# A change to a kernel

A Trainium2 kernel in raw Bass. Each change is traced through the code before it is run; then its result is given, and at the end why.

## The inputs

The reference program's inputs, by name, type and shape:

~~~text
x: float32 [32, 64, 1024]
itok_B_78_3631: int32 [32]
itok_B_0_23: int32 [32]
L0_cond_log_dt: float32 [64]
L0_cond_C: float32 [64, 64, 2]
L0_cond_log_A_real: float32 [64, 64]
L0_cond_A_imag: float32 [64, 64]
L0_cond_D: float32 [64]
L1_cond_W: float32 [1024, 1024]
L1_cond_b: float32 [1024]
L1_cond_lora_As: float32 [32, 1024, 16]
L1_cond_lora_Bs: float32 [32, 16, 1024]
~~~

## The kernel

This version passes the check below. Parts that the changes do not touch are left out, as marked.

~~~python
from contextlib import ExitStack
import concourse.bass as bass
from concourse import mybir
ALU = mybir.AluOpType
ACT = mybir.ActivationFunctionType
AX_X = mybir.AxisListType.X
F32 = mybir.dt.float32
F32R = mybir.dt.float32r
I32 = mybir.dt.int32
P = 128
B, H, L = 32, 64, 1024
N = 64
Q = 128
ND = L // Q
G = 8
NG = H // G
R = 16
SLOTS = 32
NT = B // 2
WARM = 16
PI = 3.141592653589793
TWO_PI = 6.2831850
ROUND = 12582912.0
LOG2E = 1.4426950408889634
LN2_HI = 0.693359375
LN2_LO = -2.12194440e-4
NJ = Q + 1
MA, MB = 8, 16
C_J, C_EYE, C_REV, C_M2, C_OFF, C_OFFX, C_LPOS, C_EXP, C_BM, C_SEL, C_END = (
    0, 129, 257, 385, 449, 450, 451, 459, 483, 611, 613)
def constants():
    import numpy as np
    c = np.zeros((P, C_END), np.float32)
    p = np.arange(P)
    c[:, C_J:C_J + NJ] = Q - np.arange(NJ)
    c[:, C_EYE:C_EYE + P] = np.eye(P)
    c[:, C_REV:C_REV + P] = np.eye(P)[::-1]
    c[:, C_M2:C_M2 + N] = (p[:, None] % N == np.arange(N)[None, :])
    c[:, C_OFF] = np.where(p < N, 0.25, 0.5)
    c[:, C_OFFX] = np.where(p < N, 0.0, 0.5)
    c[:, C_LPOS:C_LPOS + ND] = p[:, None] + Q * np.arange(ND)[None, :]
    c[:, C_EXP:C_EXP + MB] = MB - np.arange(MB)
    c[:, C_EXP + MB:C_EXP + MB + MA] = MB * (MA - 1 - np.arange(MA))
    c[:2 * R, C_BM:C_BM + P] = 2.0 * (p[:2 * R, None] // R == np.arange(P)[None, :] // H)
    c[3 * 32, C_SEL] = 1.0
    c[3 * 32 + 1, C_SEL] = -1.0
    c[3 * 32 + 1, C_SEL + 1] = 1.0
    return c
def conv_then_lora(nc, xT, xB, par, dvec, lens, slots, wT, bias2, loraA, loraB, consts, out):
    kpad = nc.dram_tensor("kpad", [2, G, 2 * Q], F32, kind="Internal").ap()
    with ExitStack() as ctx:
        def sb(name, shape, dt=F32, stack=ctx):
            return stack.enter_context(nc.sbuf_tensor(name, shape, dt))
        def sem(name):
            return ctx.enter_context(nc.semaphore(name))
        x = sb("x", [P, H, ND * B])
        w_hi = sb("w_hi", [P, ND, L], F32R)
        before = ExitStack()
        w_raw = sb("w_raw", [P, ND, L], stack=before)
        before.close()
        w_lo = sb("w_lo", [P, ND, L], F32R)
        cst = sb("cst", [P, C_END])
        slot_ids = sb("slot_ids", [1, B], I32)
        credit = sb("credit", [1, 8])
        mask = sb("mask", [P, ND, B])
        one = ExitStack()
        modes = sb("modes", [P, H + G, MB + MA], stack=one)
        mag = sb("mag", [P, G, NJ], stack=one)
        turn = sb("turn", [P, G, NJ], stack=one)
        phase = sb("phase", [P, G, NJ], stack=one)
        exps_rev = sb("exps_rev", [P, G, NJ], stack=one)
        vin = sb("vin", [P, G, P], stack=one)
        rot = sb("rot", [P, G, 2, N], stack=one)
        hank = sb("hank", [P, G, Q], stack=one)
        exps, toep, st = [], [], []
        for u in range(2):
            exps.append(sb(f"exps{u}", [P, G, Q], stack=one))
            toep.append(sb(f"toep{u}", [P, G, Q], stack=one))
            st.append(sb(f"st{u}", [P, G, ND - 1, B], stack=one))
        sa = sb("sa", [P, G, B], stack=one)
        sx = sb("sx", [P, G, B], stack=one)
        prm = exps[1][:].rearrange("p g j -> p (g j)")[:, 0:5 * H].rearrange("p (k h) -> p k h", k=5)
        freq = sb("freq", [P, H + G], stack=one)
        lam_own = sb("lam_own", [P, H], stack=one)
        lam_cross = sb("lam_cross", [P, H], stack=one)
        coef = sb("coef", [P, H + G, 2], stack=one)
        len_sb = sb("len_sb", [P, B], I32, stack=one)
        d_sb = sb("d_sb", [G, NG], stack=one)
        kcol = sb("kcol", [P, G], stack=one)
        krow = sb("krow", [G, Q], stack=one)
        zero = hank[0:2 * G, 0, :]
        one.close()
        two = ExitStack()
        KB = 3 * 32 + 2
        a_raw = [sb(f"a_raw{u}", [P, 2, P], stack=two) for u in range(2)]
        b_raw = [sb(f"b_raw{u}", [2 * R, L], stack=two) for u in range(2)]
        xt = [sb(f"xt{u}", [P, ND, 2, H], stack=two) for u in range(2)]
# ... lines 98 to 111 left out
        psU = ctx.enter_context(nc.psum_tensor("psU", [P, G, 256], F32))
        psY = ctx.enter_context(nc.psum_tensor("psY", [P, 2, 512], F32))
        psV = ctx.enter_context(nc.psum_tensor("psV", [P, 2, 512], F32))
        in_par = sem("in_par")
        in_small = sem("in_small")
        in_x = [sem(f"in_x{u}") for u in range(2)]
        in_w = sem("in_w")
        zeros_made = sem("zeros_made")
        zeros_stored = sem("zeros_stored")
        k_stored = sem("k_stored")
        hankel_in = sem("hankel_in")
        flipped = sem("flipped")
        toep_ready = sem("toep_ready")
        dve_step = sem("dve_step")
        rates_ready = sem("rates_ready")
        act_param = sem("act_param")
        freq_ready = sem("freq_ready")
        lam_args = sem("lam_args")
        lam_ready = sem("lam_ready")
# ... lines 131 to 136 left out
        mag_ready = sem("mag_ready")
# ... lines 138 to 140 left out
        fwd_ready = sem("fwd_ready")
        v_made = sem("v_made")
        v_ready = sem("v_ready")
# ... lines 144 to 146 left out
        krow_ready = sem("krow_ready")
# ... lines 148 to 152 left out
        y_ready = sem("y_ready")
# ... lines 154 to 177 left out
        STEPS = 5 * (ND - 2)
        HELPED = ND - 2
        CG = 4
        HS = CG + 4
        EARLY = H - G
        YQ = G // 2
        def scan_base(q):
            return 0 if isinstance(q, int) and q == 0 else q * STEPS - HELPED
        def scan_end(q):
            return scan_base(q) + STEPS - (HELPED if isinstance(q, int) and q in (0, NG - 1) else 0)
        def wait_layer1(eng):
            eng.wait_ge(y_taken, 2 + NG * YQ)
        def fraction(eng, q):
            eng.wait_ge(whole_ready, q + 1)
            eng.tensor_tensor(phase[:], turn[:], phase[:], ALU.subtract).then_inc(frac_ready, 1)
        def powers(eng, q, half):
            eng.wait_ge(sin_ready, q + 1)
            eng.wait_ge(mag_ready, q + 2)
            if not (isinstance(q, int) and q == 0):
                eng.wait_ge(v_made, q * 2 - 2 + half + 1)
                eng.wait_ge(fwd_ready, q * 2 - 2 + half + 1)
            rows = slice(4 * half, 4 * half + 4)
            eng.tensor_tensor(exps_rev[:, rows, :], phase[:, rows, :], mag[:, rows, :],
                              ALU.mult).then_inc(exps_ready, 1)
        def rotation(eng, q):
            if not (isinstance(q, int) and q == 0):
                eng.wait_ge(v_made, q * 2)
            else:
                eng.wait_ge(coef_ready, 4)
            eng.tensor_tensor(rot[:].rearrange("p c a n -> p (c a) n"),
                               cst[:, C_M2:C_M2 + N].unsqueeze(1).to_broadcast([P, 2 * G, N]),
                               coef[:, bass.ds(q * G, G), :].rearrange("p c a -> p (c a)").unsqueeze(2)
                               .to_broadcast([P, 2 * G, N]), ALU.mult).then_inc(rot_ready, 1)
        block = ctx.enter_context(nc.Block())
        @block.sync
        def _(sp):
            def load_x(g, u):
                sp.dma_start(x[:, bass.ds(g * G, G), :], xT[:, bass.ds(g * G, G), :]).then_inc(in_x[u], 16)
            def load_w(g):
                sp.dma_start(w_raw[:, bass.ds(g, 1), :], wT[:, bass.ds(g, 1), :]).then_inc(in_w, 16)
            def hankel(q, u, first=False):
                sp.wait_ge(krow_ready, q * 2 + 2)
                sp.dma_start(kpad[u, :, Q:2 * Q], krow[:]).then_inc(k_stored, 16)
                sp.wait_ge(k_stored, q * 16 + 16)
                if not first:
                    sp.wait_ge(flipped, q * 2)
                src = bass.AP(tensor=kpad.tensor, offset=u * G * 2 * Q + 1, ap=[[1, P], [2 * Q, G], [1, Q]])
                sp.dma_start(hank[:], src).then_inc(hankel_in, 16)
            sp.dma_start(prm, par).then_inc(in_par, 16)
            sp.dma_start(len_sb[:], lens).then_inc(in_small, 16)
            sp.dma_start(d_sb[:], dvec).then_inc(in_small, 16)
            sp.dma_start(slot_ids[:], slots).then_inc(in_small, 16)
            load_x(0, 0)
            sp.wait_ge(zeros_made, 1)
            sp.dma_start(kpad[:, :, 0:Q].rearrange("u c q -> (u c) q"), zero).then_inc(zeros_stored, 16)
            load_x(1, 1)
            load_w(0)
            sp.wait_ge(zeros_stored, 16)
            hankel(0, 0, first=True)
            def group(g, u, i, more_x=True):
                if more_x:
                    sp.wait_ge(in_x[u], i * 16 + 16)
                    load_x(g + 2, u)
                sp.wait_ge(in_w, g * 16 + 16)
                load_w(g + 1)
                hankel(g + 1, 1 - u)
            with sp.Fori(0, 3) as i:
                for u in range(2):
                    group(i * 2 + u, u, i)
            group(6, 0, 3, more_x=False)
            def load_xt(t, u):
                sp.dma_start(xt[u][:].rearrange("p d b h -> p (d b h)"), xB[bass.ds(t * P, P), :]).then_inc(in_xt[u], 16)
            def load_ab(t, u):
                for k in range(2):
                    s = sp.value_load(slot_ids[0:1, bass.ds(t * 2 + k, 1)], min_val=0, max_val=SLOTS - 1)
                    sp.dma_start(a_raw[u][:, k, :],
                                 loraA[bass.ds(s, 1)].rearrange("s p f -> (s p) f")).then_inc(in_a[u], 16)
                    sp.dma_start(b_raw[u][R * k:R * k + R, :],
                                 loraB[bass.ds(s, 1)].rearrange("s r f -> (s r) f")).then_inc(in_b[u], 16)
            sp.wait_ge(mag_ready, NG + 2)
            sp.wait_ge(sin_ready, NG + 1)
            for u in range(2):
                load_xt(u, u)
                load_ab(u, u)
            sp.wait_ge(rot_ready, NG + 1)
            sp.wait_ge(u_ready, 2 * NG)
            sp.wait_ge(kcol_ready, NG)
            sp.dma_start(bias[3 * 32:KB, :], bias2).then_inc(in_bias, 16)
            def tile(t, u, last=False):
                if not last:
                    sp.wait_ge(a_ready, t + 1)
                    sp.wait_ge(b_ready, t + 1)
                    load_ab(t + 2, u)
                    sp.wait_ge(h_ready, t + 1)
                    load_xt(t + 2, u)
                for half in range(2):
                    sp.wait_ge(out_taken, t * 2 + 4 + half + 1)
                    cols = slice(512 * half, 512 * half + 512)
                    sp.dma_start(out[bass.ds(t * P, P), cols], res[u][:, cols]).then_inc(out_stored[u], 16)
# ... lines 277 to 279 left out
            for u in range(2):
                tile(NT - 2 + u, u, last=True)
            for u in range(2):
                sp.wait_ge(out_stored[u], 32 * (NT // 2 + 1))
        @block.tensor
        def _(pe):
            def make_v(q):
                pe.wait_ge(rot_ready, q + 1)
                for half in range(2):
                    pe.wait_ge(exps_ready, q * 2 + half + 1)
                    if not isinstance(q, int):
                        pe.wait_ge(toep_ready, q * 2 - 2 + half + 1)
                    elif q == 1:
                        pe.wait_ge(v_ready, half + 1)
                        if half == 0:
                            pe.wait_ge(krow_ready, 2)
                    for k in range(4):
                        c = 4 * half + k
                        mm = pe.matmul(psV[:, half, k * P:(k + 1) * P], exps_rev[:, c, 1:NJ],
                                       rot[:, c, :, :].rearrange("p a n -> p (a n)"), start=True, stop=True)
                    mm.then_inc(v_made, 1)
            def inject(q, u, i):
                pe.wait_ge(in_x[u], i * 16 + 16)
                for half in range(2):
                    pe.wait_ge(v_ready, q * 2 + half + 1)
                    if not (isinstance(q, int) and q == 0):
                        pe.wait_ge(u_copied, q * 2 - 2 + half + 1)
                    for k in range(4):
                        c = 4 * half + k
                        mm = pe.matmul(psU[:, c, 0:(ND - 1) * B], vin[:, c, :],
                                       x[:, bass.ds(q * G + c, 1), 0:(ND - 1) * B].rearrange("p a f -> p (a f)"),
                                       start=True, stop=True)
                    mm.then_inc(u_ready, 1)
            def turn_k(q):
                pe.wait_ge(kcol_ready, q + 1)
                if isinstance(q, int) and q == 1:
                    pe.wait_ge(toep_ready, 1)
                pe.matmul(psV[0:G, 0, 0:Q], kcol[:], cst[:, C_REV:C_REV + Q],
                          start=True, stop=True).then_inc(k_turned, 1)
            def flip(q):
                pe.wait_ge(hankel_in, q * 16 + 16)
                for half in range(2):
                    if isinstance(q, int) and q == 0:
                        pe.wait_ge(v_ready, 2 + half + 1)
                    pe.matmul(psV[:, half, :], cst[:, C_REV:C_REV + Q],
                              hank[:, 4 * half:4 * half + 4, :].rearrange("p c j -> p (c j)"),
                              start=True, stop=True).then_inc(flipped, 1)
            def outputs(g, u):
                for r in range(YQ):
                    pe.wait_ge(y_taken, g * YQ + r + 1)
                    for k in range(2):
                        c = 2 * r + k
                        if c % 4 == 0:
                            pe.wait_ge(toep_ready, g * 2 + c // 4 + 1)
                        pe.matmul(psY[:, r % 2, k * 256:(k + 1) * 256], toep[u][:, c, :],
                                  x[:, bass.ds(g * G + c, 1), :].rearrange("p a f -> p (a f)"),
                                  start=True, stop=False)
                        if c % 4 == 0:
                            pe.wait_ge(fwd_ready, g * 2 + c // 4 + 1)
                        if c == 0:
                            pe.wait_ge(scan_step, scan_end(g))
                        mm = pe.matmul(psY[:, r % 2, k * 256 + B:(k + 1) * 256], exps[u][:, c, :],
                                       st[u][:, c, :, :].rearrange("p d b -> p (d b)"), start=False, stop=True)
                    mm.then_inc(y_ready, 1)
            pe.wait_ge(in_small, 64)
            pe.wait_ge(lam_args, 1)
            for _ in range(WARM):
                pe.matmul(psV[:, 0, 0:256], cst[:, C_EYE:C_EYE + P], cst[:, 0:256], start=True, stop=True)
            make_v(0)
            inject(0, 0, 0)
            turn_k(0)
            make_v(1)
            inject(1, 1, 0)
            flip(0)
            turn_k(1)
            with pe.Fori(0, 3) as i:
                for u in range(2):
                    g = i * 2 + u
                    outputs(g, u)
                    flip(g + 1)
                    make_v(g + 2)
                    inject(g + 2, u, i + 1)
                    turn_k(g + 2)
            outputs(6, 0)
            flip(7)
            outputs(7, 1)
            def tile(t, u):
                acc = psU[:, 4 * u:4 * u + 4, :].rearrange("p a f -> p (a f)")
                pe.wait_ge(xs_lo_ready, t + 1)
                pe.wait_ge(a_ready, t + 1)
                for c in range(ND):
                    k = c % CG
                    mm = pe.matmul(psY[32 * k:32 * k + 2 * R, u, 0:P], a_f[u][:, c, :],
                                   xt[u][:, c, :, :].rearrange("p b h -> p (b h)"),
                                   start=(c < CG), stop=(c >= ND - CG))
                mm.then_inc(h_ready, 1)
                pe.wait_ge(w_lo_ready, NG)
                pe.wait_ge(out_taken, t * 2 + 2)
                for half in range(2):
                    cols = slice(512 * half, 512 * half + 512)
                    for c in range(ND):
                        for v, w in ((xs_hi, w_hi), (xs_hi, w_lo), (xs_lo, w_hi)):
                            pe.matmul(acc[:, cols], v[u][:, c, :], w[:, c, cols],
                                      start=(c == 0 and w is w_hi and v is xs_hi), stop=False)
                    if half == 0:
                        pe.wait_ge(h_step, t * HS + HS)
                        pe.wait_ge(b_ready, t + 1)
                    pe.matmul(acc[:, cols], h_stk[u][:, :], b_stk[u][:, cols],
                              start=False, stop=True).then_inc(out_ready, 1)
            with pe.Fori(0, NT // 2) as i:
                for u in range(2):
                    tile(i * 2 + u, u)
        @block.scalar
        def _(act):
            def turns(q, part=range(G)):
                if isinstance(q, int) and q == 0:
                    act.wait_ge(in_small, 64)
                    act.wait_ge(freq_ready, 2)
                else:
                    act.wait_ge(frac_ready, q)
                for c in part:
                    a = act.activation(turn[:, c, :], cst[:, C_J:C_J + NJ], ACT.Identity,
                                       bias=cst[:, C_OFF:C_OFF + 1], scale=freq[:, bass.ds(q * G + c, 1)])
                if c == G - 1:
                    a.then_inc(turn_ready, 1)
            def sines(q):
                act.wait_ge(frac_ready, q + 1)
                act.activation(phase[:], phase[:], ACT.Sin, scale=TWO_PI).then_inc(sin_ready, 1)
            def forward(q, u):
                for half in range(2):
                    act.wait_ge(exps_ready, q * 2 + half + 1)
                    if half == 0 and not isinstance(q, int):
                        act.wait_ge(y_ready, q * YQ - YQ)
                    rows = slice(4 * half, 4 * half + 4)
                    act.activation(exps[u][:, rows, :], exps_rev[:, rows, Q - 1::-1],
                                   ACT.Copy).then_inc(fwd_ready, 1)
            def copy_v(q):
                for half in range(2):
                    act.wait_ge(v_made, q * 2 + half + 1)
                    if not (isinstance(q, int) and q == 0):
                        act.wait_ge(u_ready, q * 2 - 2 + half + 1)
                        act.wait_ge(kcol_ready, q)
                    act.activation(vin[:, 4 * half:4 * half + 4, :].rearrange("p c s -> p (c s)"),
                                   psV[:, half, :], ACT.Copy).then_inc(v_ready, 1)
            def copy_u(q, u):
                for half in range(2):
                    act.wait_ge(u_ready, q * 2 + half + 1)
                    if half == 0 and not isinstance(q, int):
                        act.wait_ge(y_ready, q * YQ - YQ)
                    rows = slice(4 * half, 4 * half + 4)
                    act.activation(st[u][:, rows, :, :].rearrange("p c d b -> p c (d b)"),
                                   psU[:, rows, 0:(ND - 1) * B], ACT.Copy).then_inc(u_copied, 1)
            def k_rows(q):
                act.wait_ge(k_turned, q + 1)
                if not (isinstance(q, int) and q == 0):
                    act.wait_ge(k_stored, q * 16)
                act.activation(krow[:, 1:Q], psV[0:G, 0, 1:Q], ACT.Copy).then_inc(krow_ready, 1)
                act.activation(krow[:, 0:1], psV[0:G, 0, 0:1], ACT.Identity,
                               bias=d_sb[:, bass.ds(q, 1)]).then_inc(krow_ready, 1)
            def copy_toep(q, u, half):
                act.wait_ge(flipped, q * 2 + half + 1)
                if half == 0 and not (isinstance(q, int) and q < 2):
                    act.wait_ge(y_ready, q * YQ - YQ)
                act.activation(toep[u][:, 4 * half:4 * half + 4, :].rearrange("p c j -> p (c j)"),
                               psV[:, half, :], ACT.Copy).then_inc(toep_ready, 1)
            def split_w(g):
                act.wait_ge(w_eye, g + 1)
                act.activation(w_hi[:, bass.ds(g, 1), :], w_raw[:, bass.ds(g, 1), :],
                               ACT.Copy).then_inc(w_hi_ready, 1)
            def take_y(g, r):
                act.wait_ge(y_ready, g * YQ + r + 1)
                act.activation(x[:, bass.ds(g * G + 2 * r, 2), :],
                               psY[:, r % 2, :].rearrange("p (a f) -> p a f", a=2), ACT.Copy).then_inc(y_taken, 1)
            act.dma_start(cst[:], consts).then_inc(in_small, 16)
            tmp = st[1][:].rearrange("p g d b -> p (g d b)")
            act.wait_ge(rates_ready, 2)
# ... lines 456 to 461 left out
            act.activation(tmp[:, 8 * H:12 * H], tmp[:, 8 * H:12 * H], ACT.Sin, scale=TWO_PI).then_inc(act_param, 1)
            sines(0)
            turns(1)
            forward(0, 0)
            copy_v(0)
            sines(1)
            copy_u(0, 0)
            k_rows(0)
            sines(2)
            forward(1, 1)
            copy_v(1)
            copy_u(1, 1)
            for half in range(2):
                copy_toep(0, 0, half)
            with act.Fori(0, 3) as i:
                for u in range(2):
                    g = i * 2 + u
                    k_rows(g + 1)
                    split_w(g)
                    turns(g + 3, range(0, 1))
                    take_y(g, 0)
                    turns(g + 3, range(1, 4))
                    take_y(g, 1)
                    turns(g + 3, range(4, 7))
                    take_y(g, 2)
                    turns(g + 3, range(7, 8))
                    take_y(g, 3)
                    for half in range(2):
                        copy_toep(g + 1, 1 - u, half)
                    copy_v(g + 2)
                    sines(g + 3)
                    forward(g + 2, u)
                    copy_u(g + 2, u)
            k_rows(7)
            split_w(6)
            for r in range(YQ):
                take_y(6, r)
            for half in range(2):
                copy_toep(7, 1, half)
            split_w(7)
            take_y(7, 0)
            def split_x(t, u):
                act.wait_ge(out_ready, t * 2 + 2)
                act.wait_ge(x1_ready, t)
                act.activation(xs_hi[u][:].rearrange("p d f -> p (d f)"),
                               xt[u][:].rearrange("p d b h -> p (d b h)"), ACT.Copy).then_inc(xs_hi_ready, 1)
            def gather_a(t, u, i):
                act.wait_ge(in_a[u], i * 32 + 32)
                act.activation(a_f[u][:].rearrange("p c (k r) -> p c k r", k=2),
                               a_raw[u][:].rearrange("p k (c r) -> p c k r", r=R), ACT.Copy).then_inc(a_ready, 1)
            def take(t, u, i):
                for half in range(2):
                    act.wait_ge(out_ready, t * 2 + 4 + half + 1)
                    if half == 0:
                        act.wait_ge(out_stored[u], i * 32 + 32)
                    act.activation(res[u][:, 512 * half:512 * half + 512],
                                   psU[:, 4 * u + 2 * half:4 * u + 2 * half + 2, :].rearrange("p a f -> p (a f)"),
                                   ACT.Copy).then_inc(out_taken, 1)
            def split_first(rows, count):
                act.wait_ge(x1_first, count)
                act.activation(xs_hi[0][:].rearrange("p d (b h) -> p d b h", b=2)[:, :, :, rows],
                               xt[0][:, :, :, rows], ACT.Copy).then_inc(first_hi, 1)
            gather_a(0, 0, 0)
            take_y(7, 1)
# ... lines 526 to 540 left out
        def _(dve):
            count = [0]
            def step(ins):
                mark(ins)
                dve.wait_ge(dve_step, count[0])
            def mark(ins):
                count[0] += 1
                ins.then_inc(dve_step, 1)
            tmp = st[1][:].rearrange("p g d b -> p (g d b)")
            def col(k, n=1):
                return tmp[:, k * H:(k + n) * H]
            def whole(q):
                dve.wait_ge(turn_ready, q + 1)
                if not (isinstance(q, int) and q == 0):
                    dve.wait_ge(exps_ready, q * 2)
                dve.tensor_scalar(phase[:], turn[:], ROUND, -ROUND, ALU.add, ALU.add).then_inc(whole_ready, 1)
            def sum_k(q):
                dve.wait_ge(v_ready, q * 2 + 2)
                if not (isinstance(q, int) and q == 0):
                    dve.wait_ge(k_turned, q)
                dve.tensor_reduce(kcol[:], vin[:, :, 0:N], AX_X, ALU.add).then_inc(kcol_ready, 1)
            def scan(q, u, fillers, helped=False):
                base = scan_base(q)
                size = 4 if helped else 5
                fillers = list(fillers)
                def fill():
                    piece = fillers.pop(0) if fillers else None
                    if piece:
                        piece[0](*piece[1:])
                s = st[u]
                own = lam_own[:, bass.ds(q * G, G)].unsqueeze(2).to_broadcast([P, G, B])
                cross = lam_cross[:, bass.ds(q * G, G)].unsqueeze(2).to_broadcast([P, G, B])
                dve.wait_ge(u_copied, q * 2 + 2)
                if not (isinstance(q, int) and q == 0):
                    dve.wait_ge(scan_step, base)
                for d in range(1, ND - 1):
                    done = base + size * (d - 1)
                    if d > 1:
                        fill()
                        dve.wait_ge(scan_step, done)
                    dve.tensor_tensor(sa[:], s[:, :, d - 1, :], own, ALU.mult).then_inc(scan_step, 1)
                    dve.tensor_tensor(sx[0:N], s[N:P, :, d - 1, :], cross[N:P], ALU.mult).then_inc(scan_step, 1)
                    if not helped:
                        dve.tensor_tensor(sx[N:P], s[0:N, :, d - 1, :], cross[0:N], ALU.mult).then_inc(scan_step, 1)
                    dve.wait_ge(scan_step, done + 1)
                    dve.tensor_tensor(s[:, :, d, :], s[:, :, d, :], sa[:], ALU.add).then_inc(scan_step, 1)
                    fill()
                    dve.wait_ge(scan_step, done + size - 1)
                    if helped:
                        dve.wait_ge(crossed, (HELPED if q else 0) + d)
                    dve.tensor_tensor(s[:, :, d, :], s[:, :, d, :], sx[:], ALU.add).then_inc(scan_step, 1)
                while fillers:
                    fill()
            dt, ea, decay, theta, tanh, eq = (col(k) for k in range(6))
            are, args = col(6), col(8, 4)
            cr, ci, aim = prm[:, 3, :], prm[:, 4, :], prm[:, 2, :]
            dve.memset(zero, 0.0).then_inc(zeros_made, 1)
            dve.memset(mag[:, :, Q:NJ], 1.0).then_inc(mag_ready, 1)
            mark(dve.memset(modes[:, H:H + G, :], 0.0))
            mark(dve.memset(coef[:, H:H + G, :], 0.0))
            step(dve.memset(freq[:, H:H + G], 0.0))
            logs = prm[:, 0:2, :].rearrange("p k h -> p (k h)")
            k2, r2, q2_, p2 = col(12, 2), col(14, 2), col(16, 2), col(18, 2)
            dve.wait_ge(in_par, 16)
# ... lines 605 to 616 left out
            dve.wait_ge(rates_ready, 2)
            dve.tensor_scalar(freq[:, 0:H], theta, 1.0 / (2 * PI), None, ALU.mult).then_inc(freq_ready, 1)
            dve.tensor_scalar(are, ea, -1.0, None, ALU.mult).then_inc(freq_ready, 1)
            dve.wait_ge(in_small, 64)
            jm = cst[:, C_EXP:C_EXP + MA + MB].unsqueeze(1).to_broadcast([P, H, MA + MB])
# ... lines 622 to 630 left out
            step(dve.tensor_tensor(args[:, 0:3 * H], args[:, 0:3 * H], wh, ALU.subtract))
            dve.tensor_scalar(args[:, 3 * H:4 * H], args[:, 2 * H:3 * H], 0.5, None, ALU.mult).then_inc(lam_args, 1)
            om, em1 = col(15), col(16)
            dve.wait_ge(act_param, 1)
# ... lines 635 to 670 left out
            powers(dve, 1, 1)
            sum_k(0)
            whole(2)
            fraction(dve, 2)
            dve.wait_ge(lam_ready, 2)
            scan(0, 0, [None, None, None, None, None, (sum_k, 1)], helped=True)
            with dve.Fori(0, 3) as i:
                for u in range(2):
                    g = i * 2 + u
                    scan(g + 1, 1 - u, [None] * 5 + [(whole, g + 3)])
                    sum_k(g + 2)
            scan(7, 1, [], helped=True)
            def x1_early(rows, n, taken):
                dve.wait_ge(y_taken, taken)
                z = x[:].rearrange("p h (d b) -> p d b h", b=B)[:, :, 0:2, rows]
                m = mask[:, :, 0:2].unsqueeze(3).to_broadcast([P, ND, 2, rows.stop - rows.start])
                dve.tensor_tensor(zt[:, :, :, rows], z, m, ALU.mult).then_inc(first_masked, 1)
                dve.wait_ge(in_xt[0], 16)
                dve.wait_ge(first_masked, n)
                dve.tensor_tensor(xt[0][:, :, :, rows], xt[0][:, :, :, rows], zt[:, :, :, rows],
                                  ALU.add).then_inc(x1_first, 1)
            def low_early(rows, n, last=False):
                dve.wait_ge(first_hi, n)
                ins = dve.tensor_tensor(xs_lo[0][:].rearrange("p d (b h) -> p d b h", b=2)[:, :, :, rows],
                                        xt[0][:, :, :, rows],
                                        xs_hi[0][:].bitcast(F32).rearrange("p d (b h) -> p d b h", b=2)[:, :, :, rows],
                                        ALU.subtract)
                if last:
                    ins.then_inc(xs_lo_ready, 1)
            def make_x1(t, u, i):
                z = x[:].rearrange("p h (d b) -> p d b h", b=B)[:, :, bass.ds(t * 2, 2), :]
                m = mask[:, :, bass.ds(t * 2, 2)].unsqueeze(3).to_broadcast([P, ND, 2, H])
                dve.tensor_tensor(zt[:], z, m, ALU.mult).then_inc(z_masked, 1)
                dve.wait_ge(in_xt[u], i * 16 + 16)
                dve.wait_ge(z_masked, t)
                dve.tensor_tensor(xt[u][:].rearrange("p d b h -> p (d b h)"),
                                  xt[u][:].rearrange("p d b h -> p (d b h)"),
                                  zt[:].rearrange("p d b h -> p (d b h)"), ALU.add).then_inc(x1_ready, 1)
            def low_x(t, u):
                dve.wait_ge(xs_hi_ready, t)
                dve.tensor_tensor(xs_lo[u][:].rearrange("p d f -> p (d f)"),
                                  xt[u][:].rearrange("p d b h -> p (d b h)"),
                                  xs_hi[u][:].rearrange("p d f -> p (d f)").bitcast(F32),
                                  ALU.subtract).then_inc(xs_lo_ready, 1)
            def stack_b(t, u, i):
                dve.wait_ge(in_b[u], i * 32 + 32)
                dve.wait_ge(out_ready, t * 2 + 2)
                dve.tensor_copy(b_stk[u][0:32, :], b_raw[u][:]).then_inc(b_hi_ready, 1)
                dve.tensor_copy(b_stk[u][32:64, :], b_raw[u][:]).then_inc(b_hi_ready, 1)
                dve.wait_ge(b_hi_ready, t * 2 + 2)
                dve.tensor_tensor(b_stk[u][64:96, :], b_raw[u][:], b_stk[u][0:32, :].bitcast(F32),
                                  ALU.subtract).then_inc(b_ready, 1)
            def stack_h(t, u):
# ... lines 724 to 735 left out
                dve.tensor_tensor(h_stk[u][32:64, :], h_f32[:], h_stk[u][0:32, :].bitcast(F32),
                                  ALU.subtract).then_inc(h_step, 1)
            x1_early(slice(0, EARLY), 1, 2 + (NG - 1) * YQ)
            for u in range(2):
                mark(dve.memset(h_stk[u][3 * 32:KB, :].bitcast(F32), 1.0))
            dve.wait_ge(in_bias, 16)
            rows = slice(3 * 32, KB)
            hi = b_stk[0][rows, :]
            dve.wait_ge(flipped, 2 * NG)
            step(dve.tensor_copy(hi, bias[rows, :]))
            step(dve.tensor_scalar(bias_t[rows, :], hi.bitcast(F32), cst[rows, C_SEL:C_SEL + 1], None, ALU.mult))
            step(dve.scalar_tensor_tensor(hi, bias[rows, :], cst[rows, C_SEL + 1:C_SEL + 2], bias_t[rows, :],
                                          ALU.mult, ALU.add))
            step(dve.tensor_copy(b_stk[1][rows, :], hi.bitcast(F32)))
            low_early(slice(0, EARLY), 1)
            x1_early(slice(EARLY, H), 2, 2 + NG * YQ)
            low_early(slice(EARLY, H), 2, last=True)
            stack_b(0, 0, 0)
            stack_h(0, 0)
# ... lines 755 to 766 left out
        def _(pool):
            def magnitude(q):
                if not (isinstance(q, int) and q == 0):
                    pool.wait_ge(exps_ready, q * 2)
                else:
                    pool.wait_ge(modes_ready, 1)
                t = modes[:, bass.ds(q * G, G), :]
                pool.tensor_tensor(mag[:, :, 0:Q].rearrange("p c (m n) -> p c m n", m=MA),
                                   t[:, :, MB:MB + MA].unsqueeze(3).to_broadcast([P, G, MA, MB]),
                                   t[:, :, 0:MB].unsqueeze(2).to_broadcast([P, G, MA, MB]),
                                   ALU.mult).then_inc(mag_ready, 1)
            def eye_w(g):
                pool.wait_ge(in_w, g * 16 + 16)
                d = w_raw[:, bass.ds(g, 1), bass.ds(g * Q, Q)]
                pool.tensor_tensor(d, d, cst[:, C_EYE:C_EYE + P].unsqueeze(1), ALU.add).then_inc(w_eye, 1)
            def low_w(g):
                pool.wait_ge(w_hi_ready, g + 1)
                pool.tensor_tensor(w_lo[:, bass.ds(g, 1), :], w_raw[:, bass.ds(g, 1), :], w_hi[:, bass.ds(g, 1), :].bitcast(F32),
                                   ALU.subtract).then_inc(w_lo_ready, 1)
# ... lines 786 to 791 left out
            def first_turns(q, part, done):
                for c in part:
                    ins = pool.tensor_scalar(turn[:, c, :], cst[:, C_J:C_J + NJ], freq[:, q * G + c:q * G + c + 1],
                                             cst[:, C_OFF:C_OFF + 1], ALU.mult, ALU.add)
                ins.then_inc(done, 1)
            def help_scan(q, u):
                pool.wait_ge(lam_ready, 2)
                pool.wait_ge(u_copied, q * 2 + 2)
                cross = lam_cross[0:N, q * G:q * G + G].unsqueeze(2).to_broadcast([N, G, B])
                for d in range(1, ND - 1):
                    if scan_base(q) + 4 * (d - 1) > 0:
                        pool.wait_ge(scan_step, scan_base(q) + 4 * (d - 1))
                    pool.tensor_tensor(sx[N:P], st[u][0:N, :, d - 1, :], cross, ALU.mult).then_inc(crossed, 1)
# ... lines 805 to 807 left out
            def col(k):
                return tmp[:, k * H:(k + 1) * H]
# ... lines 810 to 839 left out
            eye_w(7)
            pool.wait_ge(w_eye, NG)
            help_scan(7, 1)
            pool.wait_ge(crossed, 2 * HELPED)
            low_w(6)
            low_w(7)
def kernel(**inputs):
    import numpy as np
    import concourse.bacc as bacc
    from concourse.bass_utils import run_bass_kernel_spmd
    a = {k: np.asarray(v) for k, v in inputs.items()}
    both = lambda m: np.concatenate([m, m], axis=0)
    ld = np.broadcast_to(a["L0_cond_log_dt"][None, :], (P, H))
    c = a["L0_cond_C"]
    arrays = {
        "xT": np.ascontiguousarray(a["x"].reshape(B, H, ND, Q).transpose(3, 1, 2, 0).reshape(Q, H, ND * B)),
        "xB": np.ascontiguousarray(a["x"].reshape(NT, 2, H, ND, Q).transpose(0, 4, 3, 1, 2)
                                   .reshape(NT * Q, ND * 2 * H)),
        "par": np.ascontiguousarray(np.stack(
            [ld, both(a["L0_cond_log_A_real"].T), both(a["L0_cond_A_imag"].T),
             both(c[:, :, 0].T), both(c[:, :, 1].T)], axis=1)),
        "dvec": np.ascontiguousarray(a["L0_cond_D"].reshape(NG, G).T),
        "lens": np.ascontiguousarray(np.broadcast_to(a["itok_B_78_3631"][None, :], (P, B))),
        "slots": np.ascontiguousarray(a["itok_B_0_23"][None, :]),
        "wT": np.ascontiguousarray(a["L1_cond_W"].T.reshape(ND, Q, L).transpose(1, 0, 2)),
        "bias2": np.ascontiguousarray(np.broadcast_to(a["L1_cond_b"][None, :], (2, L))),
        "loraA": np.ascontiguousarray(a["L1_cond_lora_As"].reshape(SLOTS, ND, Q, R).transpose(0, 2, 1, 3)
                                      .reshape(SLOTS, Q, ND * R)),
# ... lines 868 to 871 left out
    args = [nc.dram_tensor(n, v.shape, mybir.dt.from_np(v.dtype), kind="ExternalInput").ap()
            for n, v in arrays.items()]
    out = nc.dram_tensor("out", (B * H, L), F32, kind="ExternalOutput").ap()
# ... lines 875 to 878 left out
~~~

## The check

Each version is built for the chip and then run in the instruction-level simulator with its race detector on. The run must end, and the outputs must be finite and agree with the reference within bounds. A version can fail by a data race, a semaphore race, a deadlock, NaN or inf, wrong values, a read of memory that it has not written, or a refusal by the build. The simulator fills memory that was never written with NaN and refuses most reads of bytes that still belong to an earlier tile. The race detector takes semaphore waits and drains, with what follows from them, as order. Queue order serves between TensorE's matmuls and transposes, except in the row-tile case below; on another engine it does not order a compute instruction's write after an earlier compute instruction's read, whatever the distance. It also counts as data races, when nothing orders them, two engines on one PSUM bank and 32-partition quadrant, reads included; two matmuls from different row tiles of one tiling mode into one bank and quadrant; and two Pool instructions in which different Q7 cores both read or both write the same 16 partitions, the cores being counted from each operand's start partition. A wait on an engine's compute instruction covers its earlier compute instructions. Most reads of SBUF or PSUM bytes last written under another tensor's name are refused, padding included.

## Change 1, to the kernel above

~~~diff
--- before.py
+++ after.py
@@ -26,21 +26,20 @@
 LN2_LO = -2.12194440e-4
 NJ = Q + 1
 MA, MB = 8, 16
-C_J, C_EYE, C_REV, C_M2, C_OFF, C_OFFX, C_LPOS, C_EXP, C_BM, C_SEL, C_END = (
-    0, 129, 257, 385, 449, 450, 451, 459, 483, 611, 613)
+C_J, C_EYE, C_M2, C_OFF, C_OFFX, C_LPOS, C_EXP, C_BM, C_SEL, C_END = (
+    0, 129, 257, 321, 322, 323, 331, 355, 483, 485)
 def constants():
     import numpy as np
     c = np.zeros((P, C_END), np.float32)
     p = np.arange(P)
-    c[:, C_J:C_J + NJ] = Q - np.arange(NJ)
+    c[:, C_J:C_J + NJ] = np.arange(NJ)
     c[:, C_EYE:C_EYE + P] = np.eye(P)
-    c[:, C_REV:C_REV + P] = np.eye(P)[::-1]
     c[:, C_M2:C_M2 + N] = (p[:, None] % N == np.arange(N)[None, :])
     c[:, C_OFF] = np.where(p < N, 0.25, 0.5)
     c[:, C_OFFX] = np.where(p < N, 0.0, 0.5)
     c[:, C_LPOS:C_LPOS + ND] = p[:, None] + Q * np.arange(ND)[None, :]
-    c[:, C_EXP:C_EXP + MB] = MB - np.arange(MB)
-    c[:, C_EXP + MB:C_EXP + MB + MA] = MB * (MA - 1 - np.arange(MA))
+    c[:, C_EXP:C_EXP + MB] = 1 + np.arange(MB)
+    c[:, C_EXP + MB:C_EXP + MB + MA] = MB * np.arange(MA)
     c[:2 * R, C_BM:C_BM + P] = 2.0 * (p[:2 * R, None] // R == np.arange(P)[None, :] // H)
     c[3 * 32, C_SEL] = 1.0
     c[3 * 32 + 1, C_SEL] = -1.0
@@ -68,18 +67,17 @@
         mag = sb("mag", [P, G, NJ], stack=one)
         turn = sb("turn", [P, G, NJ], stack=one)
         phase = sb("phase", [P, G, NJ], stack=one)
-        exps_rev = sb("exps_rev", [P, G, NJ], stack=one)
+        pows = sb("pows", [P, G, NJ], stack=one)
         vin = sb("vin", [P, G, P], stack=one)
         rot = sb("rot", [P, G, 2, N], stack=one)
-        hank = sb("hank", [P, G, Q], stack=one)
         exps, toep, st = [], [], []
-        for u in range(2):
+        def group_buffers(u):
             exps.append(sb(f"exps{u}", [P, G, Q], stack=one))
             toep.append(sb(f"toep{u}", [P, G, Q], stack=one))
             st.append(sb(f"st{u}", [P, G, ND - 1, B], stack=one))
+        group_buffers(0)
         sa = sb("sa", [P, G, B], stack=one)
         sx = sb("sx", [P, G, B], stack=one)
-        prm = exps[1][:].rearrange("p g j -> p (g j)")[:, 0:5 * H].rearrange("p (k h) -> p k h", k=5)
         freq = sb("freq", [P, H + G], stack=one)
         lam_own = sb("lam_own", [P, H], stack=one)
         lam_cross = sb("lam_cross", [P, H], stack=one)
@@ -88,7 +86,9 @@
         d_sb = sb("d_sb", [G, NG], stack=one)
         kcol = sb("kcol", [P, G], stack=one)
         krow = sb("krow", [G, Q], stack=one)
-        zero = hank[0:2 * G, 0, :]
+        group_buffers(1)
+        prm = exps[1][:].rearrange("p g j -> p (g j)")[:, 0:5 * H].rearrange("p (k h) -> p k h", k=5)
+        zero = toep[1][0:2 * G, 0, :]
         one.close()
         two = ExitStack()
         KB = 3 * 32 + 2
@@ -119,9 +119,7 @@
         zeros_made = sem("zeros_made")
         zeros_stored = sem("zeros_stored")
         k_stored = sem("k_stored")
-        hankel_in = sem("hankel_in")
-        flipped = sem("flipped")
-        toep_ready = sem("toep_ready")
+        toep_ready = [sem(f"toep_ready{u}") for u in range(2)]
         dve_step = sem("dve_step")
         rates_ready = sem("rates_ready")
         act_param = sem("act_param")
@@ -197,7 +195,7 @@
                 eng.wait_ge(v_made, q * 2 - 2 + half + 1)
                 eng.wait_ge(fwd_ready, q * 2 - 2 + half + 1)
             rows = slice(4 * half, 4 * half + 4)
-            eng.tensor_tensor(exps_rev[:, rows, :], phase[:, rows, :], mag[:, rows, :],
+            eng.tensor_tensor(pows[:, rows, :], phase[:, rows, :], mag[:, rows, :],
                               ALU.mult).then_inc(exps_ready, 1)
         def rotation(eng, q):
             if not (isinstance(q, int) and q == 0):
@@ -215,14 +213,14 @@
                 sp.dma_start(x[:, bass.ds(g * G, G), :], xT[:, bass.ds(g * G, G), :]).then_inc(in_x[u], 16)
             def load_w(g):
                 sp.dma_start(w_raw[:, bass.ds(g, 1), :], wT[:, bass.ds(g, 1), :]).then_inc(in_w, 16)
-            def hankel(q, u, first=False):
+            def toeplitz(q, u):
                 sp.wait_ge(krow_ready, q * 2 + 2)
                 sp.dma_start(kpad[u, :, Q:2 * Q], krow[:]).then_inc(k_stored, 16)
                 sp.wait_ge(k_stored, q * 16 + 16)
-                if not first:
-                    sp.wait_ge(flipped, q * 2)
+                if not isinstance(q, int) or q > 1:
+                    sp.wait_ge(y_ready, q * YQ - YQ)
                 src = bass.AP(tensor=kpad.tensor, offset=u * G * 2 * Q + 1, ap=[[1, P], [2 * Q, G], [1, Q]])
-                sp.dma_start(hank[:], src).then_inc(hankel_in, 16)
+                sp.dma_start(toep[u][:], src).then_inc(toep_ready[u], 16)
             sp.dma_start(prm, par).then_inc(in_par, 16)
             sp.dma_start(len_sb[:], lens).then_inc(in_small, 16)
             sp.dma_start(d_sb[:], dvec).then_inc(in_small, 16)
@@ -233,15 +231,17 @@
             load_x(1, 1)
             load_w(0)
             sp.wait_ge(zeros_stored, 16)
-            hankel(0, 0, first=True)
+            toeplitz(0, 0)
             def group(g, u, i, more_x=True):
                 if more_x:
                     sp.wait_ge(in_x[u], i * 16 + 16)
                     load_x(g + 2, u)
                 sp.wait_ge(in_w, g * 16 + 16)
                 load_w(g + 1)
-                hankel(g + 1, 1 - u)
-            with sp.Fori(0, 3) as i:
+                toeplitz(g + 1, 1 - u)
+            group(0, 0, 0)
+            group(1, 1, 0)
+            with sp.Fori(1, 3) as i:
                 for u in range(2):
                     group(i * 2 + u, u, i)
             group(6, 0, 3, more_x=False)
@@ -260,6 +260,7 @@
                 load_xt(u, u)
                 load_ab(u, u)
             sp.wait_ge(rot_ready, NG + 1)
+            sp.wait_ge(fwd_ready, 2 * NG)
             sp.wait_ge(u_ready, 2 * NG)
             sp.wait_ge(kcol_ready, NG)
             sp.dma_start(bias[3 * 32:KB, :], bias2).then_inc(in_bias, 16)
@@ -287,15 +288,13 @@
                 pe.wait_ge(rot_ready, q + 1)
                 for half in range(2):
                     pe.wait_ge(exps_ready, q * 2 + half + 1)
-                    if not isinstance(q, int):
-                        pe.wait_ge(toep_ready, q * 2 - 2 + half + 1)
-                    elif q == 1:
-                        pe.wait_ge(v_ready, half + 1)
+                    if not (isinstance(q, int) and q == 0):
+                        pe.wait_ge(v_ready, q * 2 - 2 + half + 1)
                         if half == 0:
-                            pe.wait_ge(krow_ready, 2)
+                            pe.wait_ge(krow_ready, q * 2)
                     for k in range(4):
                         c = 4 * half + k
-                        mm = pe.matmul(psV[:, half, k * P:(k + 1) * P], exps_rev[:, c, 1:NJ],
+                        mm = pe.matmul(psV[:, half, k * P:(k + 1) * P], pows[:, c, 0:Q],
                                        rot[:, c, :, :].rearrange("p a n -> p (a n)"), start=True, stop=True)
                     mm.then_inc(v_made, 1)
             def inject(q, u, i):
@@ -312,25 +311,15 @@
                     mm.then_inc(u_ready, 1)
             def turn_k(q):
                 pe.wait_ge(kcol_ready, q + 1)
-                if isinstance(q, int) and q == 1:
-                    pe.wait_ge(toep_ready, 1)
-                pe.matmul(psV[0:G, 0, 0:Q], kcol[:], cst[:, C_REV:C_REV + Q],
+                pe.matmul(psV[0:G, 0, 0:Q], kcol[:], cst[:, C_EYE:C_EYE + Q],
                           start=True, stop=True).then_inc(k_turned, 1)
-            def flip(q):
-                pe.wait_ge(hankel_in, q * 16 + 16)
-                for half in range(2):
-                    if isinstance(q, int) and q == 0:
-                        pe.wait_ge(v_ready, 2 + half + 1)
-                    pe.matmul(psV[:, half, :], cst[:, C_REV:C_REV + Q],
-                              hank[:, 4 * half:4 * half + 4, :].rearrange("p c j -> p (c j)"),
-                              start=True, stop=True).then_inc(flipped, 1)
-            def outputs(g, u):
+            def outputs(g, u, i):
                 for r in range(YQ):
                     pe.wait_ge(y_taken, g * YQ + r + 1)
                     for k in range(2):
                         c = 2 * r + k
-                        if c % 4 == 0:
-                            pe.wait_ge(toep_ready, g * 2 + c // 4 + 1)
+                        if c == 0:
+                            pe.wait_ge(toep_ready[u], i * 16 + 16)
                         pe.matmul(psY[:, r % 2, k * 256:(k + 1) * 256], toep[u][:, c, :],
                                   x[:, bass.ds(g * G + c, 1), :].rearrange("p a f -> p (a f)"),
                                   start=True, stop=False)
@@ -350,19 +339,16 @@
             turn_k(0)
             make_v(1)
             inject(1, 1, 0)
-            flip(0)
             turn_k(1)
             with pe.Fori(0, 3) as i:
                 for u in range(2):
                     g = i * 2 + u
-                    outputs(g, u)
-                    flip(g + 1)
+                    outputs(g, u, i)
                     make_v(g + 2)
                     inject(g + 2, u, i + 1)
                     turn_k(g + 2)
-            outputs(6, 0)
-            flip(7)
-            outputs(7, 1)
+            outputs(6, 0, 3)
+            outputs(7, 1, 3)
             def tile(t, u):
                 acc = psU[:, 4 * u:4 * u + 4, :].rearrange("p a f -> p (a f)")
                 pe.wait_ge(xs_lo_ready, t + 1)
@@ -411,7 +397,7 @@
                     if half == 0 and not isinstance(q, int):
                         act.wait_ge(y_ready, q * YQ - YQ)
                     rows = slice(4 * half, 4 * half + 4)
-                    act.activation(exps[u][:, rows, :], exps_rev[:, rows, Q - 1::-1],
+                    act.activation(exps[u][:, rows, :], pows[:, rows, 1:NJ],
                                    ACT.Copy).then_inc(fwd_ready, 1)
             def copy_v(q):
                 for half in range(2):
@@ -436,12 +422,6 @@
                 act.activation(krow[:, 1:Q], psV[0:G, 0, 1:Q], ACT.Copy).then_inc(krow_ready, 1)
                 act.activation(krow[:, 0:1], psV[0:G, 0, 0:1], ACT.Identity,
                                bias=d_sb[:, bass.ds(q, 1)]).then_inc(krow_ready, 1)
-            def copy_toep(q, u, half):
-                act.wait_ge(flipped, q * 2 + half + 1)
-                if half == 0 and not (isinstance(q, int) and q < 2):
-                    act.wait_ge(y_ready, q * YQ - YQ)
-                act.activation(toep[u][:, 4 * half:4 * half + 4, :].rearrange("p c j -> p (c j)"),
-                               psV[:, half, :], ACT.Copy).then_inc(toep_ready, 1)
             def split_w(g):
                 act.wait_ge(w_eye, g + 1)
                 act.activation(w_hi[:, bass.ds(g, 1), :], w_raw[:, bass.ds(g, 1), :],
@@ -467,12 +447,10 @@
             sines(1)
             copy_u(0, 0)
             k_rows(0)
-            sines(2)
             forward(1, 1)
             copy_v(1)
+            sines(2)
             copy_u(1, 1)
-            for half in range(2):
-                copy_toep(0, 0, half)
             with act.Fori(0, 3) as i:
                 for u in range(2):
                     g = i * 2 + u
@@ -486,8 +464,6 @@
                     take_y(g, 2)
                     turns(g + 3, range(7, 8))
                     take_y(g, 3)
-                    for half in range(2):
-                        copy_toep(g + 1, 1 - u, half)
                     copy_v(g + 2)
                     sines(g + 3)
                     forward(g + 2, u)
@@ -496,8 +472,6 @@
             split_w(6)
             for r in range(YQ):
                 take_y(6, r)
-            for half in range(2):
-                copy_toep(7, 1, half)
             split_w(7)
             take_y(7, 0)
             def split_x(t, u):
@@ -595,7 +569,7 @@
             are, args = col(6), col(8, 4)
             cr, ci, aim = prm[:, 3, :], prm[:, 4, :], prm[:, 2, :]
             dve.memset(zero, 0.0).then_inc(zeros_made, 1)
-            dve.memset(mag[:, :, Q:NJ], 1.0).then_inc(mag_ready, 1)
+            dve.memset(mag[:, :, 0:1], 1.0).then_inc(mag_ready, 1)
             mark(dve.memset(modes[:, H:H + G, :], 0.0))
             mark(dve.memset(coef[:, H:H + G, :], 0.0))
             step(dve.memset(freq[:, H:H + G], 0.0))
@@ -677,8 +651,7 @@
             with dve.Fori(0, 3) as i:
                 for u in range(2):
                     g = i * 2 + u
-                    scan(g + 1, 1 - u, [None] * 5 + [(whole, g + 3)])
-                    sum_k(g + 2)
+                    scan(g + 1, 1 - u, [None] * 5 + [(whole, g + 3)] + [None] * 3 + [(sum_k, g + 2)])
             scan(7, 1, [], helped=True)
             def x1_early(rows, n, taken):
                 dve.wait_ge(y_taken, taken)
@@ -741,7 +714,6 @@
             dve.wait_ge(in_bias, 16)
             rows = slice(3 * 32, KB)
             hi = b_stk[0][rows, :]
-            dve.wait_ge(flipped, 2 * NG)
             step(dve.tensor_copy(hi, bias[rows, :]))
             step(dve.tensor_scalar(bias_t[rows, :], hi.bitcast(F32), cst[rows, C_SEL:C_SEL + 1], None, ALU.mult))
             step(dve.scalar_tensor_tensor(hi, bias[rows, :], cst[rows, C_SEL + 1:C_SEL + 2], bias_t[rows, :],
@@ -771,7 +743,7 @@
                 else:
                     pool.wait_ge(modes_ready, 1)
                 t = modes[:, bass.ds(q * G, G), :]
-                pool.tensor_tensor(mag[:, :, 0:Q].rearrange("p c (m n) -> p c m n", m=MA),
+                pool.tensor_tensor(mag[:, :, 1:NJ].rearrange("p c (m n) -> p c m n", m=MA),
                                    t[:, :, MB:MB + MA].unsqueeze(3).to_broadcast([P, G, MA, MB]),
                                    t[:, :, 0:MB].unsqueeze(2).to_broadcast([P, G, MA, MB]),
                                    ALU.mult).then_inc(mag_ready, 1)
@@ -852,7 +824,8 @@
     ld = np.broadcast_to(a["L0_cond_log_dt"][None, :], (P, H))
     c = a["L0_cond_C"]
     arrays = {
-        "xT": np.ascontiguousarray(a["x"].reshape(B, H, ND, Q).transpose(3, 1, 2, 0).reshape(Q, H, ND * B)),
+        "xT": np.ascontiguousarray(a["x"].reshape(B, H, ND, Q)[..., ::-1].transpose(3, 1, 2, 0)
+                                   .reshape(Q, H, ND * B)),
         "xB": np.ascontiguousarray(a["x"].reshape(NT, 2, H, ND, Q).transpose(0, 4, 3, 1, 2)
                                    .reshape(NT * Q, ND * 2 * H)),
         "par": np.ascontiguousarray(np.stack(
~~~

### Trace

**Step 1. Hunks in order.**
- Constants: `C_REV` goes, later columns shift, and `C_J` and the two exponent tables now ascend.
- Buffers: `exps_rev` becomes `pows` and `hank` goes. `exps1`, `toep1`, `st1` are allocated after `krow`, and `zero` is now a view of `toep[1]`.
- Semaphores: `hankel_in` and `flipped` go. `toep_ready` becomes a pair counted by DMA.
- SP: `toeplitz` loads `toep[u]` directly, groups 0 and 1 are unrolled, and `fwd_ready` is waited before the bias load.
- TensorE: `flip` goes, `make_v` waits on `v_ready` and `krow_ready`, `turn_k` uses the identity, and `outputs` waits on `toep_ready[u]`.
- ScalarE: `copy_toep` goes, `forward` reads `pows[:, rows, 1:NJ]`, and `sines(2)` follows `copy_v(1)`.
- VectorE: the memset of ones moves to `mag` column 0, `sum_k(g + 2)` becomes a filler, and the `flipped` wait goes.
- Pool: `magnitude` writes `1:NJ`.
- Host: `xT` is reversed within each chunk.

**Step 2. Do the constant columns add up?** EYE 129+128=257, M2 257+64=321, OFF 321, OFFX 322, LPOS 323+8=331, EXP 331+24=355, BM 355+128=483, SEL 483+2=485. Ten names meet ten values. The warm-up reads columns 0 to 255, all loaded.

**Step 3. Does the reversal keep the values?** `mag[1+16m+n]` has exponent (1+n)+16m, so 1 to 128, and column 0 is 1.0. `turn` uses j = 0..128. `pows[j]` is therefore the j-th power.
- `make_v` takes powers 0..127 at partition p. Partition p of `x` now holds position 127−p, whose weight into the chunk-end state is power p. This agrees.
- `sum_k` gives k[p] in natural order, and the identity turns it into `krow` without reversal. D lands on index 0.
- `toep[p,c,j]` reads `kpad` at 1+p+j, that is k[j−(127−p)], or zero when negative. This matches the reversed input.
- `forward` takes powers 1..128, as the old reversed slice did.
- Outputs leave on partition j in natural order, and the residual `xB` is natural.

The left-out lines 622 to 630 and 635 to 670 build `modes` and `lam`. Whether they name single columns of `modes` is not visible.

**Step 4. Who orders `toep[u]`?** `toeplitz(q,u)` waits `krow_ready` 2q+2, stores, waits `k_stored` 16q+16, and for q>1 waits `y_ready` 4(q−1).
- q=0, 1: the buffer has had no matmul reader. `toep[1]` held the zeros, and SP waited `zeros_stored` 16 first.
- q=2: `y_ready` 4 is the end of `outputs(0)`.
- q=4 in the loop: 12, the end of `outputs(2)`.
- q=7: 24, the end of `outputs(5)`.

Readers wait `toep_ready[u]` at `i*16+16`. For g=6 and g=7, i=3 gives 64, and each buffer receives four DMAs (0,2,4,6 and 1,3,5,7). Two loads on one semaphore never overlap, because the second needs the reader's `y_ready`. That respects the Trainium skill's DMA page, which says only the full sixteen means landed and warns of in-flight DMAs sharing a semaphore.

**Step 5. Can a store into `kpad[u]` overtake the load two groups earlier?** Store q needs `k_rows(q)`, hence `turn_k(q)`. TensorE issues that after `outputs(q−2)`, which waited for that load. For q=2, `outputs(0)` waits 16. Closed. `krow` is protected by `act.wait_ge(k_stored, q * 16)`.

**Step 6. psV without the flips.** Bank `half` is written by `make_v(q)` after `v_ready` 2q−2+half+1. Bank 0 also waits `krow_ready` 2q, which covers both `krow` copies of q−1. `turn_k(q)` needs `kcol_ready` q+1, hence both copies of V, so no reader remains in bank 0. For q=2: v_ready 3 and krow_ready 4. For q=7: 13 and 14. There is no bank conflict.

**Step 7. Can the moved waits deadlock?** A scan has 11 fill places: one at d=1, two at each of d=2..6. Index 9 is the first at d=6, so `sum_k(g+2)` waits there for `copy_v(g+2)`. That copy needs `make_v(g+2)` after `outputs(g)`, which needs the finished `scan(g)` and not `scan(g+1)`. `whole(g+3)` at index 5 comes earlier and feeds `sines(g+3)`, which follows that copy.

In the prologue, `copy_v(1)` needs `make_v(1)`, `krow_ready` 2 and `u_ready`, none behind `sines(2)`. `fraction(2)` precedes `scan(0)`. SP issues `load_w(g+1)` and `load_x(g+2)` before the toeplitz wait of the same group, so `split_w(1)` has `load_w(1)` from group 0. No cycle appears.

**Step 8. Does moving `sines(2)` expose `prm` or `tmp`?** `forward(1,1)` overwrites `prm` in `exps1` after `exps_ready` 3. `powers(1,0)` needs `v_made` 1, hence `rotation(0)`, which waits `coef_ready` 4. The printed chain puts coefficient work first. `copy_u(1,1)` over `tmp` still follows `sines(2)`.

**Step 9. The second phase lies over these buffers.** Offsets up to `rot` (27520 to 31616) are unchanged. `exps0` now takes 31616 to 35712, `toep0` ends at 39808 and `st0` at 46976. `sa`, `sx` and the small ones run to 51104, then `exps1`, `toep1` and `st1` to 66464. Group 1 starts 32 bytes later than the old 51072. The total shrinks.

The wait `flipped` guarded hank's old place, now `exps0`. Its last reader is `outputs(6)`, covered by `x1_early` waiting `y_taken` 30.

**Step 10. What now lies over `sa`, `sx`, `lam` and `krow`?** That range formerly held part of `st0`. The last scan(7) instruction reads `sx` (48000 to 49024), and no VectorE wait follows it before the first `zt` write. After `dve.wait_ge(first_masked, n)` every later VectorE write is ordered, and ScalarE's `xs_hi[0]` follows `x1_first`. `a_f` follows `take_y(7,0)`, hence scan(7). Only `zt` lying over `sx`, or over `krow` during its last store, would race. Lines 98 to 111, which place `zt`, are left out, so no fault follows.

**Step 11. Is the bias load safe?** `rot_ready` 9 implies `v_made` 16. `fwd_ready` 16 covers `pows`, and `u_ready` 16 with `kcol_ready` 8 covers `vin`. These cover that unchanged range.

**Step 12. Weighing.** No printed line breaks a value, an order or a count. The riskiest new access is the DMA into `toep[u]`, closed by `sp.wait_ge(y_ready, q * YQ - YQ)`. The residual risks are the unseen position of `zt` and unseen uses of `modes` columns. The version is expected to pass.

Verdict before the run: it passes the check (chance of passing: 68 in 100).

### Result

The version passed the check.

## Why change 1 passed

A near version failed with a semaphore race:

~~~text
SemaphoreRace: SP (I-73) increments semaphore 108:toep_ready from 16 to 32 and is not ordered after PE (I-2608)'s wait for it >= 16, which can be met by SP (I-65) (incremented it to 16) and also by this update: on hardware the wait may pass after either.
~~~

From that version to this one:

~~~diff
--- before.py
+++ after.py
@@ -120,5 +120,5 @@
         zeros_stored = sem("zeros_stored")
         k_stored = sem("k_stored")
-        toep_ready = sem("toep_ready")
+        toep_ready = [sem(f"toep_ready{u}") for u in range(2)]
         dve_step = sem("dve_step")
         rates_ready = sem("rates_ready")
@@ -221,5 +221,5 @@
                     sp.wait_ge(y_ready, q * YQ - YQ)
                 src = bass.AP(tensor=kpad.tensor, offset=u * G * 2 * Q + 1, ap=[[1, P], [2 * Q, G], [1, Q]])
-                sp.dma_start(toep[u][:], src).then_inc(toep_ready, 16)
+                sp.dma_start(toep[u][:], src).then_inc(toep_ready[u], 16)
             sp.dma_start(prm, par).then_inc(in_par, 16)
             sp.dma_start(len_sb[:], lens).then_inc(in_small, 16)
@@ -314,5 +314,5 @@
                 pe.matmul(psV[0:G, 0, 0:Q], kcol[:], cst[:, C_EYE:C_EYE + Q],
                           start=True, stop=True).then_inc(k_turned, 1)
-            def outputs(g, u):
+            def outputs(g, u, i):
                 for r in range(YQ):
                     pe.wait_ge(y_taken, g * YQ + r + 1)
@@ -320,5 +320,5 @@
                         c = 2 * r + k
                         if c == 0:
-                            pe.wait_ge(toep_ready, g * 16 + 16)
+                            pe.wait_ge(toep_ready[u], i * 16 + 16)
                         pe.matmul(psY[:, r % 2, k * 256:(k + 1) * 256], toep[u][:, c, :],
                                   x[:, bass.ds(g * G + c, 1), :].rearrange("p a f -> p (a f)"),
@@ -344,10 +344,10 @@
                 for u in range(2):
                     g = i * 2 + u
-                    outputs(g, u)
+                    outputs(g, u, i)
                     make_v(g + 2)
                     inject(g + 2, u, i + 1)
                     turn_k(g + 2)
-            outputs(6, 0)
-            outputs(7, 1)
+            outputs(6, 0, 3)
+            outputs(7, 1, 3)
             def tile(t, u):
                 acc = psU[:, 4 * u:4 * u + 4, :].rearrange("p a f -> p (a f)")
~~~

The easiest place to break was the arrival count for the two `toep` buffers. `toeplitz(1, 1)` has no `y_ready` wait, because `if not isinstance(q, int) or q > 1` skips it. Its load can therefore be issued before TensorE has passed the `toep_ready` wait in `outputs(0, ...)`, which comes after the `y_taken` wait there.

The near version counted both loads on one `toep_ready`. The message names SP I-65 (to 16) and SP I-73 (16 to 32) against PE I-2608's wait for 16. From the values these are the loads for groups 0 and 1 and the wait of `outputs(0)`. That wait could be met by either increment. The rule comes from the message. The Trainium skill's DMA page adds that with two DMAs in flight on one semaphore the later one's early engine completions can fill the earlier one's count, so group 0's matrix could be read before it landed (not run on a chip).

`toep_ready = [sem(f"toep_ready{u}") for u in range(2)]` separates the counts. On `toep_ready[0]` the next increment is group 2's, and SP issues that load only after `sp.wait_ge(y_ready, q * YQ - YQ)` with value 4. By then `outputs(0)` has finished and its wait for 16 is past. Group 7's load likewise waits for 24, after `outputs(5)`. The last waits, `i*16+16` with i=3, give 64 for four loads each.

The trace in hindsight. Step 4 decided it: one semaphore per buffer, with each reload behind the reader's `y_ready`. The near version already had the `y_ready` wait; it lacked the semaphore per buffer.

Step 10 is false in "no VectorE wait follows it before the first `zt` write": `x1_early` first runs `dve.wait_ge(y_taken, taken)` with 30. That value covers `take_y(6, 3)`, not scan(7), so the doubt about `sx` stayed open there. Step 2's "reads columns 0 to 255" is short by one: the stationary operand `C_EYE:C_EYE + P` also reaches column 256, which is loaded too.

The pass settles, for the simulator, the placement of `zt` and the uses of `modes` columns. Steps 3, 9 and 10 rested partly on left-out lines.

To carry over. When loads into alternating buffers replace an engine copy, check for each wait whether the next DMA increment of that semaphore is ordered after the wait or after the increments that the wait counts; if it is ordered after neither, add a wait before that load that orders it, or give each buffer its own semaphore.
